# A change to a kernel

A Trainium2 kernel in raw Bass. Each change is traced through the code before it is run; then its result is given, and at the end why.

## The inputs

From the reference program:

~~~python
kernel_name = 'mk_adaln_d2_jaxref_r8_3db664'
~~~

The reference program's inputs, by name, type and shape:

~~~text
L0_attn_x: float32 [32, 256, 128]
L0_attn_Wq: float32 [128, 128]
L0_attn_Wk: float32 [32, 128]
L0_attn_Wv: float32 [32, 128]
L0_attn_Wo: float32 [128, 128]
L0_attn_E: float32 [255, 8]
L0_ffn_Wg: float32 [16, 128]
L0_ffn_W1: float32 [16, 128, 128]
L0_ffn_b1: float32 [16, 128]
L0_ffn_W2: float32 [16, 128, 128]
L0_ffn_b2: float32 [16, 128]
L0_ffn_W3: float32 [16, 128, 128]
L0_ffn_b3: float32 [16, 128]
L0_c: float32 [32, 128]
L0_wmod: float32 [128, 768]
L1_attn_W_in: float32 [512, 128]
L1_attn_conv_w: float32 [256, 1, 4]
L1_attn_conv_b: float32 [256]
L1_attn_W_x: float32 [40, 256]
L1_attn_W_dt: float32 [256, 8]
L1_attn_b_dt: float32 [256]
L1_attn_A_log: float32 [256, 16]
L1_attn_D_param: float32 [256]
L1_attn_W_out: float32 [128, 256]
L1_ffn_weight: float32 [128, 128]
L1_ffn_aux_weight1: float32 [128, 128]
L1_ffn_aux_weight2: float32 [128, 128]
L1_ffn_bias: float32 [128]
L1_c: float32 [32, 128]
L1_wmod: float32 [128, 768]
~~~

## The kernel

This version passes the check below. Parts that the changes do not touch are left out, as marked.

~~~python
from contextlib import ExitStack
import concourse.bass as bass
from concourse import mybir
F32 = mybir.dt.float32
BF16 = mybir.dt.bfloat16
I32 = mybir.dt.int32
ALU = mybir.AluOpType
ACT = mybir.ActivationFunctionType
AX_X = mybir.AxisListType.X
P = 128
B, T, D = 32, 256, 128
PAIRS = B // 2
TOK = 2 * T
TILES = TOK // P
EPS = 1e-5
H, G, HD = 16, 4, 8
QB = 8
NB = T // QB
KROWS = G * HD
QROWS = KROWS + QB * HD
MAX_POS = 128
CHUNKS = 2 * NB // 2
GROUPS = 4
CPG = CHUNKS // GROUPS
BPG = 2 * CPG
PIECES = 4
NE, NG, TOPK, TOPG, ROUTE_SCALE = 16, 4, 4, 2, 2.5
# ... lines 28 to 42 stand in the diff
    ("ffn_w_t", (P, D)), ("ffn_a1", (P, D)), ("ffn_a2", (P, D)), ("ffn_b", (P, 1)),
# ... lines 44 to 50 stand in the diff
        def sb(name, shape, dt=F32):
            return ctx.enter_context(nc.sbuf_tensor(name, shape, dt))
        def sem(name):
            s = ctx.enter_context(nc.semaphore(name))
            sems.append(s)
            return s
        bank = [ctx.enter_context(nc.psum_tensor(f"bank{k}", [P, 512], F32)) for k in range(8)]
        wq_rep = sb("wq_rep", [P, H, QROWS])
        wk_t = sb("wk_t", [P, KROWS])
        wv_t = sb("wv_t", [P, P])
        wo_x = sb("wo_x", [P, G, D])
        wg_t = sb("wg_t", [P, P])
        w1_t = sb("w1_t", [P, NE, P])
        w3_t = sb("w3_t", [P, NE, P])
# ... lines 65 to 71 stand in the diff
        wx_bc = sb("wx_bc", [P, NH, SROWS])
        w_dtx = sb("w_dtx", [P, NH, DI])
        b_dt = sb("b_dt", [P, NH])
        neg_a = sb("neg_a", [P, NH * NS])
        d_par = sb("d_par", [P, NH])
        wout_t = sb("wout_t", [P, NH, D])
        ffn_w = sb("ffn_w", [P, D])
        ffn_b = sb("ffn_b", [P, 1])
        ident = sb("ident", [P, P])
# ... lines 81 to 84 left out
        sel_n = sb("sel_n", [SROWS, 32, P], BF16)
# ... lines 86 to 108 left out
        y_a = sb("y_a", [P, TOK])
# ... lines 110 to 117 left out
        h_b = sb("h_b", [P, TOK])
        y_b = sb("y_b", [P, TOK])
        xn_b = y_b[:, :].rearrange("p (t d) -> p t d", t=TILES)
        st_f = sb("st_f", [P, TILES, 6])
        mv_f = sb("mv_f", [P, TILES, 2])
        sd_f = sb("sd_f", [P, TILES])
        rstd_f = sb("rstd_f", [P, TILES])
        nw_f = sb("nw_f", [P, TILES])
        h_f = sb("h_f", [P, TOK])
        dg = h_f[:, :].rearrange("p (i c) -> p i c", i=BPG)
# ... lines 128 to 133 stand in the diff
        equal = sb("equal", [P, TILES, NE])
        prefix = sb("prefix", [P, TILES, NE])
        top8 = sb("top8", [P, TILES, 8])
        few = sb("few", [P, TILES])
        gmax = sb("gmax", [P, TILES, NG])
# ... lines 139 to 146 stand in the diff
        dt_s = sb("dt_s", [P, NH, TOK])
        dt_x = sb("dt_x", [P, NH, TOK])
# ... lines 149 to 158 stand in the diff
        act_t = cut(CONV + 1024, 1024).rearrange("p (h t) -> p h t", h=NH)
        act_z = cut(CONV + 2048, 1024).rearrange("p (h t) -> p h t", h=NH)
        gz_t = cut(CONV + 3072, 1024).rearrange("p (h t) -> p h t", h=NH)
        sp_e = acc
        sp_l = act_t
        sp_u = act_z
        sp_r = gz_t
        bc_rest = cut(5120, 512)
        da = [cut(k * 1024, 1024).rearrange("p (h t) -> p h t", h=NH) for k in range(2)]
        ring = [cut(2048 + k * 1024, 1024).rearrange("p (h t) -> p h t", h=NH) for k in range(3)]
        spare = probs_t[:, :, :, :].rearrange("p k i c -> p (k i c)")
        ring += [spare[:, k * 1024:(k + 1) * 1024].rearrange("p (h t) -> p h t", h=NH) for k in range(RING - 3)]
        c_s = [cut(5120 + k * 512, 512) for k in range(2)] + [spare[:, 3072 + k * 512:3584 + k * 512] for k in range(2)]
        loaded_late = ctx.enter_context(nc.semaphore("loaded_late"))
        loaded = sem("loaded")
        cleared = sem("cleared")
        g0 = sem("g0")
        s_silu = sem("s_silu")
        s_mod = sem("s_mod")
        s_modv = sem("s_modv")
        s_nega = sem("s_nega")
        s_dtx = sem("s_dtx")
        s_m1 = sem("s_m1")
        s_m1c = sem("s_m1c")
        s_wc = sem("s_wc")
# ... lines 184 to 209 left out
        with nc.Block() as block:
            @block.sync
            def _(sp):
                for name, dst in loads:
                    sp.dma_start(dst, dram[name]).then_inc(loaded, 16)
# ... lines 215 to 220 left out
            def _(pe):
# ... lines 222 to 230 left out
                nc.tensor.matmul(bank[3][:, 0:D], ffn_a1, ffn_w_t, start=True, stop=True).then_inc(s_m1, 1)
                pe.wait_ge(s_m1c, 1)
                nc.tensor.matmul(bank[4][:, 0:D], ffn_m1, ffn_a2, start=True, stop=True).then_inc(s_wc, 1)
            @block.scalar
            def _(act):
                act.wait_ge(loaded, LOADED)
                nc.scalar.activation(c_silu, c_t, ACT.Silu).then_inc(s_silu, 1)
                nc.scalar.activation(neg_a[:, :], neg_a[:, :], ACT.Exp).then_inc(s_nega, 1)
                act.wait_ge(s_dtx, 1)
                for k in range(NH):
                    nc.scalar.activation(w_dtx[:, k, :], bank[1 + k][:, 0:DI], ACT.Copy)
                act.wait_ge(s_m1, 1)
                nc.scalar.activation(ffn_m1, bank[3][:, 0:D], ACT.Copy).then_inc(s_m1c, 1)
                act.wait_ge(s_wc, 1)
                nc.scalar.activation(ffn_w[:, :], bank[4][:, 0:D], ACT.Copy)
# ... lines 246 to 252 stand in the diff
                dve.wait_ge(s_mod, 1)
                n = 0
                for m in range(12):
                    src = bank[0][:, m * B:(m + 1) * B]
                    if m % 6 in (SA, SB):
                        nc.vector.tensor_copy(mod[:, m, :], src)
                    elif m % 6 in (CA, CB):
                        nc.vector.tensor_scalar(mod[:, m, :], src, 1.0, None, ALU.add)
                    else:
                        nc.vector.tensor_scalar(sgn, src, 0.0, 2.0, ALU.is_ge, ALU.mult).then_inc(s_modv, 1)
                        nc.vector.tensor_scalar(mod[:, m, :], src, -1.0, None, ALU.mult).then_inc(s_modv, 1)
# ... lines 264 to 269 left out
                        nc.vector.scalar_tensor_tensor(mod[:, m, :], sgn, -1.0, mod[:, m, :], ALU.add, ALU.mult).then_inc(s_modv, 1)
                        n += 1
                        dve.wait_ge(s_modv, n)
        xa_in, xr_in = sem("xa_in"), sem("xr_in")
        ke_in = [sem(f"ke_in{q}") for q in range(PIECES)]
        a_st, a_mv, a_sd, a_rstd, a_xn, a_tr, a_h = (sem("a_" + n) for n in ("st", "mv", "sd", "rstd", "xn", "tr", "h"))
        b_st, b_mv, b_sd, b_rstd, b_xn, b_tr, b_h = (sem("b_" + n) for n in ("st", "mv", "sd", "rstd", "xn", "tr", "h"))
        a_k, a_kc, a_v, a_vc, a_q, a_qm = (sem("a_" + n) for n in ("k", "kc", "v", "vc", "q", "qm"))
# ... lines 278 to 286 stand in the diff
        s_dtp, s_spr, s_sp1, s_sp2, s_sp3, s_spv, s_dt = (sem("s_" + n) for n in ("dtp", "spr", "sp1", "sp2", "sp3", "spv", "dt"))
        s_bb, s_cb, s_da, s_cs, s_dbx, s_h, s_hc, s_hs, s_late, s_y, s_g, s_yv = (
            sem("s_" + n) for n in ("bb", "cb", "da", "cs", "dbx", "h", "hc", "hs", "late", "y", "g", "yv"))
        a_nw, n_nw, f_nw = sem("a_nw"), sem("n_nw"), sem("f_nw")
        n_st, n_mv, n_sd, n_rstd, n_xn, n_tr, n_h = (sem("n_" + n) for n in ("st", "mv", "sd", "rstd", "xn", "tr", "h"))
        s_hl, s_yl, f_o, f_y, f_back, f_x3, f_m, f_t, f_g, f_x, o_out = (
            sem(n) for n in ("s_hl", "s_yl", "f_o", "f_y", "f_back", "f_x3", "f_m", "f_t", "f_g", "f_x", "o_out"))
        f_st, f_mv, f_sd, f_rstd, f_xn, f_tr, f_h = (sem("f_" + n) for n in ("st", "mv", "sd", "rstd", "xn", "tr", "h"))
        numbers = sorted(s.num for s in sems)
        assert numbers == list(range(numbers[0], numbers[0] + len(sems)))
        def clear_semaphores():
            with nc.Block() as block:
                @block.sync
                def _(sp):
                    sp.sem_clear(range(numbers[0], numbers[-1] + 1))
# ... lines 302 to 308 left out
        LN_F = dict(nw=nw_f, s_nw=f_nw, st=st_f, mv=mv_f, sd=sd_f, rstd=rstd_f, xn=xn_f, h=h_f, s_st=f_st, s_mv=f_mv, s_sd=f_sd,
# ... lines 310 to 314 left out
        def tile(ap, t):
            return ap[:, t * P:(t + 1) * P]
# ... lines 317 to 324 left out
        def ln_std_scalar(act, L):
            act.wait_ge(L["s_mv"], 1)
            nc.scalar.activation(L["sd"][:, :], L["mv"][:, :, 1], ACT.Sqrt, bias=eps_c[:, :]).then_inc(L["s_sd"], 1)
# ... lines 328 to 330 left out
        def ln_root_gpsimd(pool, L):
            v, y, t, n = L["sd"][:, :], L["rstd"][:, :], L["nw"][:, :], 2
            pool.wait_ge(L["s_mv"], 1)
            nc.gpsimd.tensor_scalar(v, L["mv"][:, :, 1], EPS, None, ALU.add).then_inc(L["s_nw"], 1)
            pool.wait_ge(L["s_nw"], 1)
            nc.gpsimd.tensor_scalar(y.bitcast(I32), v.bitcast(I32), -0.5, float(ROOT_SEED), ALU.mult, ALU.add).then_inc(L["s_nw"], 1)
            for k in range(ROOT_STEPS):
                pool.wait_ge(L["s_nw"], n)
                nc.gpsimd.tensor_tensor(t, v, y, ALU.mult).then_inc(L["s_nw"], 1)
                pool.wait_ge(L["s_nw"], n + 1)
                nc.gpsimd.tensor_tensor(t, t, y, ALU.mult).then_inc(L["s_nw"], 1)
                pool.wait_ge(L["s_nw"], n + 2)
                nc.gpsimd.tensor_scalar(t, t, -0.5, 1.5, ALU.mult, ALU.add).then_inc(L["s_nw"], 1)
                pool.wait_ge(L["s_nw"], n + 3)
                nc.gpsimd.tensor_tensor(y, y, t, ALU.mult).then_inc(L["s_rstd"] if k == ROOT_STEPS - 1 else L["s_nw"], 1)
                n += 4
# ... lines 347 to 357 left out
        def ln_out_scalar(act, L, p, shift, scale, src):
            act.wait_ge(L["s_tr"], 1)
            for b in range(2):
                last = nc.scalar.activation(half(L["h"], b), half(src, b), ACT.Identity, bias=scale_of(shift, p, b),
                                            scale=scale_of(scale, p, b))
# ... lines 363 to 382 left out
        def a_keys_scalar(act, after_scores):
# ... lines 384 to 387 left out
            nc.scalar.activation(k_t[:, :], bank[7][0:KROWS, :], ACT.Copy).then_inc(a_kc, 1)
        def a_values_in_scalar(act):
            act.wait_ge(a_v, 1)
            nc.scalar.activation(v_s[:, :, :], tokens(bank[7])[:, :, 0:KROWS], ACT.Copy).then_inc(a_vc, 1)
        def a_spread_sync(sp, b, q):
            n = NB // PIECES
            sp.dma_start(ke[0:KROWS, q * n:(q + 1) * n, :],
                         half(k_t, b).unsqueeze(1).broadcast_to([KROWS, n, T])).then_inc(ke_in[q], 16)
# ... lines 396 to 415 left out
        def a_query_vector(dve, u):
# ... lines 417 to 419 left out
            nc.vector.tensor_tensor(q_st[:, NB * b:NB * (b + 1), h:h + 2, :],
                                    query_bank(u)[0:QROWS, :].rearrange("p (h i a) -> p i h a", h=2, a=QB), m, ALU.mult).then_inc(a_qm, 1)
# ... lines 422 to 426 left out
        def a_chunk_tensor(pe, c, after_f):
            if c < CHUNKS:
                b, i0 = c // (CHUNKS // 2), 2 * (c % (CHUNKS // 2))
                if b:
                    pe.wait_ge(ke_in[i0 // (NB // PIECES)], 16)
# ... lines 432 to 437 left out
                last.then_inc(a_s, 1)
# ... lines 439 to 472 left out
        def a_max_vector(dve, c):
            if c < CHUNKS:
                dve.wait_ge(a_s, c + 1)
                nc.vector.tensor_reduce(nmax[:, 2 * c:2 * c + 2], bank[c % 2][:, :].rearrange("p (k t) -> p k t", k=2),
                                        AX_X, ALU.max, negate=True).then_inc(a_max, 1)
        def a_chunk_vector(dve, c):
            g = group_at(c, VALUES)
            if g is not None:
# ... lines 481 to 486 left out
                nc.vector.tensor_tensor(dg[:, :, :], rinv[:, cols].unsqueeze(2).broadcast_to([P, BPG, G * QB]),
                                        mask_d[:, :].unsqueeze(1).broadcast_to([P, BPG, G * QB]), ALU.mult).then_inc(a_dg, 1)
            g = group_at(c, SCALED)
            if g is not None:
                dve.wait_ge(a_r, g + 1)
                cols = slice(BPG * g, BPG * (g + 1))
                nc.vector.tensor_tensor(ao[:, cols, :, :].rearrange("p i g a -> p (i g a)"), ao_raw[:, :], inverse_bank(g)[:, :],
                                        ALU.mult).then_inc(a_on, 1)
        def a_chunk_scalar(act, c, after_f):
            k = c - 2
            if 0 <= k < CHUNKS:
                if k and k % CPG == 0:
                    act.wait_ge(a_pv, k // CPG)
                elif k == 0 and after_f:
                    act.wait_ge(s_hl, LATE + 1)
                act.wait_ge(a_t, k + 1)
                i0 = 2 * (k % CPG)
                nc.scalar.activation(probs_t[:, :, i0:i0 + 2, :].rearrange("p k i c -> p k (i c)"),
                                     bank[2][:, :].rearrange("p (k c) -> p k c", k=2), ACT.Copy).then_inc(a_tc, 1)
            if c < CHUNKS:
# ... lines 507 to 509 left out
                for k in range(2):
                    i = 2 * c + k
                    last = nc.scalar.activation(probs[:, c % 2, k, :], bank[c % 2][:, k * T:(k + 1) * T], ACT.Exp,
                                                bias=nmax[:, i:i + 1], accum_out=rsum[:, i:i + 1])
                last.then_inc(a_exp, 1)
            g = group_at(c, VALUES)
            if g is not None:
# ... lines 517 to 519 left out
                nc.scalar.activation(ao_raw[:, :], bank[3][:, :], ACT.Copy).then_inc(a_ao, 1)
# ... lines 521 to 534 left out
        def a_end_vector(dve, with_b):
            dve.wait_ge(a_back, 1)
            dve.wait_ge(xr_in, 16)
            if with_b:
                dve.wait_ge(b_x, 1)
            nc.vector.tensor_tensor(x1[:, :, :], x_res[:, :, :], tokens(bank[7]), ALU.add).then_inc(a_res, 1)
        def m_logits_tensor(pe):
            pe.wait_ge(b_h, 1)
            for t in range(TILES):
                last = nc.tensor.matmul(tile(bank[7], t), tile(h_b, t), wg_t[:, :], start=True, stop=True)
            last.then_inc(m_logit, 1)
        def m_logits_scalar(act):
            act.wait_ge(m_logit, 1)
            nc.scalar.activation(gate[:, :, :], tokens(bank[7])[:, :, 0:NE], ACT.Exp, scale=-1.0).then_inc(m_exp, 1)
# ... lines 549 to 556 stand in the diff
            if keep is not None:
                last = nc.scalar.activation(keep[0:SROWS, :], src[0:SROWS, :], ACT.Copy)
            last.then_inc(s_cp, 1)
        def split_first_vector(dve, src, parts, rest, s_cp, s_rest):
            dve.wait_ge(s_cp, 1)
            nc.vector.tensor_tensor(rest[0:SROWS, :], src[0:SROWS, :], parts[:, :], ALU.subtract).then_inc(s_rest, 1)
        def split_next_scalar(act, parts, rest, s_rest, s_mid):
            act.wait_ge(s_rest, 1)
            for k in range(1, PARTS):
                last = nc.scalar.activation(parts[32 * k:32 * k + 32, :], rest[32 * k:32 * k + 32, :], ACT.Copy)
            last.then_inc(s_mid, 1)
        def split_last_vector(dve, parts, rest, s_mid, s_done):
            dve.wait_ge(s_mid, 1)
            nc.vector.tensor_tensor(parts[64:96, :], rest[64:96, :], parts[64:96, :], ALU.subtract).then_inc(s_done, 1)
        ROUTE_STEPS = 21
        def m_route_vector(dve, k):
            if k == 0:
                dve.wait_ge(m_exp, 1)
            else:
                dve.wait_ge(m_ch, k)
# ... lines 577 to 581 left out
            few_e = few[:, :].unsqueeze(2).broadcast_to([P, TILES, NE])
            if k == 0:
                nc.vector.tensor_scalar(gate[:, :, :], gate[:, :, :], 1.0, None, ALU.add).then_inc(m_ch, 1)
            elif k == 1:
                nc.vector.reciprocal(score[:, :, :], gate[:, :, :]).then_inc(m_ch, 1)
            elif k == 2:
                nc.vector.tensor_reduce(gmax[:, :, :], score[:, :, :].rearrange("p t (g k) -> p t g k", g=NG), AX_X,
                                        ALU.max).then_inc(m_ch, 1)
            elif k == 3:
                nc.vector.tensor_tensor(beats[:, :, :, :], other, own, ALU.is_gt)
                nc.vector.tensor_tensor(ties[:, :, :, :], other, own, ALU.is_equal).then_inc(m_ch, 1)
            elif k == 4:
                nc.vector.tensor_tensor(ties[:, :, :, :].rearrange(flat_g), ties[:, :, :, :].rearrange(flat_g),
                                        tie[:, :].unsqueeze(1).broadcast_to([P, TILES, NG * NG]), ALU.mult).then_inc(m_ch, 1)
            elif k == 5:
                nc.vector.tensor_tensor(beats[:, :, :, :], beats[:, :, :, :], ties[:, :, :, :], ALU.add).then_inc(m_ch, 1)
            elif k == 6:
                nc.vector.tensor_reduce(grank[:, :, :], beats[:, :, :, :], AX_X, ALU.add).then_inc(m_ch, 1)
            elif k == 7:
                nc.vector.tensor_scalar(grank[:, :, :], grank[:, :, :], TOPG - 0.5, None, ALU.is_lt).then_inc(m_ch, 1)
            elif k == 8:
                nc.vector.tensor_tensor(masked[:, :, :].rearrange(flat_e, g=NG), score[:, :, :].rearrange(flat_e, g=NG), open_,
                                        ALU.mult).then_inc(m_ch, 1)
            elif k == 9:
                nc.vector.scalar_tensor_tensor(masked[:, :, :].rearrange(flat_e, g=NG), open_, -1.0,
                                               masked[:, :, :].rearrange(flat_e, g=NG), ALU.add, ALU.add).then_inc(m_ch, 1)
            elif k == 10:
                for t in range(TILES):
                    last = nc.vector.max(top8[:, t, :], masked[:, t, :])
                last.then_inc(m_ch, 1)
            elif k == 11:
                nc.vector.tensor_tensor(picked[:, :, :], masked[:, :, :], fourth, ALU.is_gt)
                nc.vector.tensor_tensor(equal[:, :, :], masked[:, :, :], fourth, ALU.is_equal).then_inc(m_ch, 1)
            elif k == 12:
                for t in range(TILES):
                    nc.vector.tensor_tensor_scan(prefix[:, t, :], equal[:, t, :], zero64[:, :], 0.0, ALU.add, ALU.add)
                nc.vector.tensor_reduce(few[:, :], picked[:, :, :], AX_X, ALU.add).then_inc(m_ch, 1)
            elif k == 13:
                nc.vector.tensor_tensor(prefix[:, :, :], prefix[:, :, :], few_e, ALU.add).then_inc(m_ch, 1)
            elif k == 14:
                nc.vector.scalar_tensor_tensor(equal[:, :, :], prefix[:, :, :], TOPK + 0.5, equal[:, :, :], ALU.is_lt,
                                               ALU.mult).then_inc(m_ch, 1)
            elif k == 15:
                nc.vector.tensor_tensor(picked[:, :, :], picked[:, :, :], equal[:, :, :], ALU.add).then_inc(m_ch, 1)
            elif k == 16:
                nc.vector.tensor_tensor(picked[:, :, :], picked[:, :, :], score[:, :, :], ALU.mult).then_inc(m_ch, 1)
            elif k == 17:
                nc.vector.tensor_reduce(few[:, :], picked[:, :, :], AX_X, ALU.add).then_inc(m_ch, 1)
            elif k == 18:
                nc.vector.reciprocal(few[:, :], few[:, :]).then_inc(m_ch, 1)
# ... lines 632 to 680 stand in the diff
        def m_back_tensor(pe):
            pe.wait_ge(b_y, 1)
            back_tensor(y_b, bank[4], b_back)
        def m_end_vector(dve, after_f):
            dve.wait_ge(b_back, 1)
            if after_f:
                dve.wait_ge(o_out, 16)
            nc.vector.tensor_tensor(x_b[:, :, :], x1[:, :, :], tokens(bank[4]), ALU.add).then_inc(b_x, 1)
            dve.wait_ge(b_x, 1)
            ln_stats_vector(dve, LN_S, x_b)
        def s_in_tensor(pe, part):
            pe.wait_ge(n_h, 1)
            for k in (0, 1) if part == 0 else (2, 3):
                nc.tensor.matmul(bank[4 + k][:, :], win_t[:, k * P:(k + 1) * P], h_b[:, :], start=True, stop=True).then_inc(s_xz, 1)
        def s_z_scalar(act, h):
            act.wait_ge(s_xz, NH + h + 1)
            nc.scalar.activation(gz_t[:, h, :], bank[6 + h][:, :], ACT.Tanh, scale=0.5).then_inc(s_z, 1)
        def s_conv_vector(dve, h, part):
            a, x = (ap.rearrange("p (b t) -> p b t", b=2) for ap in (acc[:, h, :], bank[4 + h][:, :]))
            if part == 0:
                dve.wait_ge(s_xz, h + 1)
                nc.vector.tensor_scalar(a, x, conv_w[:, h, KC - 1:KC], None, ALU.mult).then_inc(s_cv, 1)
            for back in (1,) if part == 0 else range(2, KC):
                dve.wait_ge(s_cv, KC * h + back)
                nc.vector.scalar_tensor_tensor(a[:, :, back:], x[:, :, 0:T - back], conv_w[:, h, KC - 1 - back:KC - back],
                                               a[:, :, back:], ALU.mult, ALU.add).then_inc(s_cv, 1)
        def s_conv_scalar(act, h):
            act.wait_ge(s_cv, KC * (h + 1))
            nc.scalar.activation(act_t[:, h, :], acc[:, h, :], ACT.Tanh, bias=conv_b[:, h:h + 1], scale=0.5).then_inc(s_ct, 1)
        def s_half_vector(dve, h):
            dve.wait_ge(s_cv, KC * (h + 1))
            nc.vector.tensor_scalar(act_z[:, h, :], acc[:, h, :], 0.5, conv_b[:, h:h + 1], ALU.mult, ALU.add).then_inc(s_cz, 1)
        def s_gate_vector(dve, h):
            dve.wait_ge(s_cz, h + 1)
            dve.wait_ge(s_ct, h + 1)
            nc.vector.scalar_tensor_tensor(x_conv[:, h, :], act_t[:, h, :], 1.0, act_z[:, h, :], ALU.add, ALU.mult).then_inc(s_xc, 1)
        def s_zgate_vector(dve, h):
            dve.wait_ge(s_z, h + 1)
            nc.vector.scalar_tensor_tensor(z_gate[:, h, :], gz_t[:, h, :], 1.0, bank[6 + h][:, :], ALU.add, ALU.mult).then_inc(s_zg, 1)
# ... lines 720 to 733 left out
        def s_step_scalar(act, h):
            act.wait_ge(s_dtp, h + 1)
            nc.scalar.activation(sp_e[:, h, :], bank[5 + h][:, :], ACT.Abs, bias=b_dt[:, h:h + 1]).then_inc(s_sp1, 1)
        def s_relu_vector(dve, h):
# ... lines 738 to 740 left out
            nc.vector.tensor_scalar(sp_r[:, h, :], bank[5 + h][:, :], b_dt[:, h:h + 1], 0.0, ALU.add, ALU.max).then_inc(s_spr, 1)
        def s_exp_scalar(act):
            act.wait_ge(s_sp1, NH)
            nc.scalar.activation(sp_e[:, :, :], sp_e[:, :, :], ACT.Exp, scale=-1.0).then_inc(s_sp2, 1)
        def s_log_scalar(act):
            act.wait_ge(s_sp2, 1)
            nc.scalar.activation(sp_l[:, :, :], sp_e[:, :, :], ACT.Ln, bias=1.0).then_inc(s_sp3, 1)
        def s_step_vector(dve, k):
            if k == 0:
                dve.wait_ge(s_sp2, 1)
                nc.vector.tensor_scalar(sp_u[:, :, :], sp_e[:, :, :], 1.0, None, ALU.add).then_inc(s_spv, 1)
# ... lines 752 to 759 left out
            else:
                dve.wait_ge(s_spv, 3)
                dve.wait_ge(s_sp3, 1)
                nc.vector.tensor_tensor(dt_s[:, :, :], sp_r[:, :, :], sp_l[:, :, :], ALU.add).then_inc(s_dt, 1)
                dve.wait_ge(s_dt, 1)
                nc.vector.tensor_tensor(dt_x[:, :, :], dt_s[:, :, :], x_conv[:, :, :], ALU.mult).then_inc(s_dt, 1)
# ... lines 766 to 769 left out
        def s_b_tensor(pe, n):
# ... lines 771 to 774 left out
            nc.tensor.matmul(b_bank(n)[:, :], sel_n[:, n, :], bc_parts[:, :], start=True, stop=True).then_inc(s_bb, 1)
        def s_c_tensor(pe, n):
# ... lines 777 to 781 left out
            nc.tensor.matmul(bank[5][:, :], sel_n[:, NS + n, :], bc_parts[:, :], start=True, stop=True).then_inc(s_cb, 1)
# ... lines 783 to 788 left out
        def s_sum_tensor(pe, k, with_scores):
            if k == 0 and with_scores:
                pe.wait_ge(a_ao, GROUPS)
            if k == PAIRS_N - 1:
                pe.wait_ge(s_hl, LATE + 1)
# ... lines 794 to 812 left out
        def s_c_scalar(act, n):
# ... lines 814 to 816 left out
            nc.scalar.activation(c_s[n % len(c_s)], bank[5][:, :], ACT.Copy).then_inc(s_cs, 1)
        def s_input_vector(dve, n, with_scores):
# ... lines 819 to 828 left out
            nc.vector.tensor_tensor(ring[n % RING], dt_x[:, :, :], b_bank(n)[:, :].unsqueeze(1).broadcast_to([P, NH, TOK]),
                                    ALU.mult).then_inc(s_dbx, 1)
        def s_scan_vector(dve, n):
# ... lines 832 to 837 left out
            nc.vector.tensor_tensor_scan(r, da[n % 2].rearrange("p h t -> p (h t)"), r, 0.0, ALU.mult,
                                         ALU.add).then_inc(s_h if n < NS - LATE else s_late, 1)
        def s_read_gpsimd(pool, n):
            late = n - (NS - LATE)
            if late < 0:
                pool.wait_ge(s_h, n + 1)
                pool.wait_ge(s_cs, n + 1)
            else:
                pool.wait_ge(s_late, late + 1)
            r = ring[n % RING]
            nc.gpsimd.tensor_tensor(r, r, c_s[n % len(c_s)].unsqueeze(1).broadcast_to([P, NH, TOK]),
                                    ALU.mult).then_inc(s_hc if late < 0 else s_hl, 1)
            if n % 2 and n // 2 in ADDED:
                if late < 0:
                    pool.wait_ge(s_hc, n + 1)
                else:
                    pool.wait_ge(s_hl, late + 1)
                nc.gpsimd.tensor_tensor(ring[(n - 1) % RING], ring[(n - 1) % RING], r, ALU.add).then_inc(s_hs if late < 0 else s_hl, 1)
        def s_end_vector(dve, h):
            dve.wait_ge(s_yl, 1)
            nc.vector.scalar_tensor_tensor(z_gate[:, h, :], z_gate[:, h, :], 0.5, bank[2 + h][:, :], ALU.mult, ALU.mult).then_inc(s_g, 1)
            dve.wait_ge(s_g, h + 1)
            nc.vector.scalar_tensor_tensor(z_gate[:, h, :], x_conv[:, h, :], d_par[:, h:h + 1], z_gate[:, h, :],
                                           ALU.mult, ALU.add).then_inc(s_yv, 1)
# ... lines 862 to 872 left out
        def f_res_vector(dve):
            dve.wait_ge(f_back, 1)
            nc.vector.tensor_tensor(x_b[:, :, :], x_b[:, :, :], tokens(bank[3]), ALU.add).then_inc(f_x3, 1)
            dve.wait_ge(f_x3, 1)
            ln_stats_vector(dve, LN_F, x_b)
        def f_mix_tensor(pe):
            pe.wait_ge(f_h, 1)
            nc.tensor.matmul(bank[3][:, :], ffn_w[:, :], h_f[:, :], start=True, stop=True).then_inc(f_m, 1)
        def f_mix_scalar(act):
            act.wait_ge(f_m, 1)
            nc.scalar.activation(y_f[:, :], bank[3][:, :], ACT.Tanh, bias=ffn_b[:, :]).then_inc(f_t, 1)
# ... lines 884 to 891 left out
        def f_end_vector(dve):
            dve.wait_ge(f_back, 2)
            nc.vector.tensor_tensor(x_b[:, :, :], x_b[:, :, :], tokens(bank[3]), ALU.add).then_inc(f_x, 1)
# ... lines 895 to 1026 left out
        SPLIT0 = ROUTE0 + -(-ROUTE_STEPS // ROUTE_IN)
# ... lines 1028 to 1044 left out
        def start_scalar(act, n, ps, pn):
            if ps is not None and n < len(TAIL):
                a_chunk_scalar(act, TAIL[n], False)
            if pn is not None and n == 1:
                a_values_in_scalar(act)
            if ps is not None:
                if n == BESIDE["end"]:
                    a_end_scalar(act, ps)
                if n == BESIDE["add"]:
                    ln_std_scalar(act, LN_B)
                if n == BESIDE["turned"]:
                    ln_out_scalar(act, LN_B, ps, SB, CB, bank[7])
# ... lines 1057 to 1065 stand in the diff
                    a_chunk_vector(dve, TAIL[n])
                if n == BESIDE["add"]:
                    a_end_vector(dve, pb is not None)
                    dve.wait_ge(a_res, 1)
                    ln_stats_vector(dve, LN_B, x1)
# ... lines 1071 to 1080 stand in the diff
                m_route_vector(dve, k)
        def turn(ps, pn, pb, pf, further_loads=()):
            slots = range(SLOTS)
            scan = range(NS if ps is not None or pb is not None or pn is not None else 0)
            with nc.Block() as block:
                @block.sync
                def _(sp):
                    if pn is not None:
                        sp.dma_start(x_a[:, :, :], x_pair(pn)).then_inc(xa_in, 16)
                    for name, dst in further_loads:
                        sp.dma_start(dst, dram[name]).then_inc(loaded_late, 16)
                    if ps is not None:
                        sp.dma_start(x_res[:, :, :], x_pair(ps)).then_inc(xr_in, 16)
# ... lines 1094 to 1101 stand in the diff
                        if ps is not None:
                            sp.wait_ge(a_s, CHUNKS)
# ... lines 1104 to 1109 stand in the diff
                    if pf is not None:
# ... lines 1111 to 1120 stand in the diff
                        ln_root_gpsimd(pool, LN_S)
                    if pb is not None:
                        for n in range(NS - LATE):
                            s_read_gpsimd(pool, n)
                @block.tensor
                def _(pe):
                    if pb is not None:
                        m_up_tensor(pe, 0)
                    for slot in slots:
# ... lines 1130 to 1138 stand in the diff
                        if ps is not None and chunk_of(slot) is not None:
                            a_chunk_tensor(pe, chunk_of(slot), pf is not None)
                        if pb is not None and slot < NE:
                            m_expert_tensor(pe, slot)
                    for n in scan:
                        if pn is not None and n < LONE:
                            a_query_tensor(pe, n, ps is not None)
                        if n == 0:
                            if pb is not None:
                                s_b_tensor(pe, 1)
                            start_tensor(pe, 0, ps, pn)
                        if pb is not None and n + 2 < NS:
# ... lines 1151 to 1217 left out
        with nc.Block() as block:
            @block.sync
            def _(sp):
                sp.wait_ge(loaded_late, LOADED_LATE)
# ... lines 1222 to 1228 left out
def kernel(**inputs):
# ... lines 1230 to 1232 left out
    f = {k: np.asarray(v) for k, v in inputs.items()}
    one = np.float32
    def cols(w):
        return w.transpose(2, 0, 1).reshape(w.shape[2], -1)
    def halves(w):
        return w.reshape(NH, P, -1).transpose(1, 0, 2).reshape(P, -1)
    wq = f["L0_attn_Wq"].reshape(H, HD, D)
    wo = f["L0_attn_Wo"].reshape(D, G, H // G, HD)
    wo_x = np.zeros((H // G, G, HD, G, D), one)
    for g in range(G):
        wo_x[:, g, :, g, :] = wo[:, g].transpose(1, 2, 0)
# ... lines 1244 to 1250 stand in the diff
    mask_q = np.zeros((QROWS, G, QB), one)
    for r in rows:
        if r < KROWS:
            mask_q[r, r // HD, :] = (1.0 / HD) ** 0.5
        else:
            mask_q[r, :, (r - KROWS) // HD] = (1.0 / HD) ** 0.5
    ha = np.arange(P)
    mask_d = ((ha[:, None] // QB // (H // G) == np.arange(G * QB)[None, :] // QB)
              & (ha[:, None] % QB == np.arange(G * QB)[None, :] % QB)).astype(one)
    sel_r = (ha[:, None] // QB % (H // G) == np.arange(P)[None, :] // 32).astype(one)
    j = np.arange(NG)
    tie = np.tile((j[None, :] < j[:, None]).astype(one).reshape(1, -1), (P, 1))
    bf16 = mybir.dt.np(BF16)
    sel_n = np.repeat((np.arange(SROWS)[:, None] % 32 == np.arange(32)[None, :]), P, axis=1).astype(bf16)
    arrays = {
        "x": f["L0_attn_x"], "wq_rep": np.tile(wq.transpose(2, 0, 1), (1, 1, QROWS // HD)), "wk_t": f["L0_attn_Wk"].T,
        "wv_t": np.tile(f["L0_attn_Wv"].T, (1, P // KROWS)), "wo_x": wo_x, "e_shift": e_shift,
        "wg_t": np.tile(f["L0_ffn_Wg"].T, (1, P // NE)), "w1_t": cols(f["L0_ffn_W1"]), "w3_t": cols(f["L0_ffn_W3"]),
        "w2_t": cols(f["L0_ffn_W2"]), "b1_c": f["L0_ffn_b1"].T, "b3_c": f["L0_ffn_b3"].T, "b2_r": b2,
        "c_t": np.concatenate([f["L0_c"].T, f["L1_c"].T], 1), "wmod": np.concatenate([f["L0_wmod"], f["L1_wmod"]], 1),
        "win_t": f["L1_attn_W_in"].T, "conv_w": halves(f["L1_attn_conv_w"][:, 0, :]), "conv_b": halves(f["L1_attn_conv_b"][:, None]),
        "wx_bc": halves(np.tile(w_x[DTR:].T, (1, PARTS))), "wx_dt": w_x[:DTR], "wdt_t": f["L1_attn_W_dt"].T,
        "b_dt": halves(f["L1_attn_b_dt"][:, None]), "a_log": halves(f["L1_attn_A_log"]), "d_par": halves(f["L1_attn_D_param"][:, None]),
        "wout_t": halves(f["L1_attn_W_out"].T), "ffn_w_t": f["L1_ffn_weight"].T, "ffn_a1": f["L1_ffn_aux_weight1"],
        "ffn_a2": f["L1_ffn_aux_weight2"], "ffn_b": f["L1_ffn_bias"][:, None], "ident": np.eye(P, dtype=one),
        "mask_q": mask_q, "mask_d": mask_d, "sel_r": sel_r, "tie": tie, "sel_n": sel_n,
    }
    nc = bacc.Bacc("TRN2", target_bir_lowering=False, num_devices=1)
    dram, given = {}, {}
    for name, shape in IN_SHAPES:
        v = np.ascontiguousarray(arrays[name].reshape(shape))
# ... lines 1282 to 1287 stand in the diff
~~~

## The check

Each version is built for the chip and then run in the instruction-level simulator with its race detector on. The run must end, and the outputs must be finite and agree with the reference within bounds. A version can fail by a data race, a semaphore race, a deadlock, NaN or inf, wrong values, a read of memory that it has not written, or a refusal by the build. The simulator fills memory that was never written with NaN and refuses most reads of bytes that still belong to an earlier tile.

## Change 1, to the kernel above

~~~diff
--- before.py
+++ after.py
@@ -28,15 +28,17 @@
 DI, NH, NS, DTR, KC = 256, 2, 16, 8, 4
 PARTS = 3
 SROWS = PARTS * 32
+WROWS = 32
 LATE = 2
 RING = 6
+WB = 3
 ROOT_SEED = 0x5F3759DF
 ROOT_STEPS = 3
 SA, CA, GA, SB, CB, GB = range(6)
 IN_SHAPES = [
     ("x", (PAIRS, TOK, D)), ("wq_rep", (P, H * QROWS)), ("wk_t", (P, KROWS)), ("wv_t", (P, P)),
     ("wo_x", (P, G * D)), ("e_shift", (QB * HD, NB * T)), ("wg_t", (P, P)), ("w1_t", (P, NE * P)),
-    ("w3_t", (P, NE * P)), ("w2_t", (P, NE * P)), ("b1_c", (P, NE)), ("b3_c", (P, NE)), ("b2_r", (SROWS, D)),
+    ("w3_t", (P, NE * P)), ("w2_t", (P, NE * P)), ("b1_c", (P, NE)), ("b3_c", (P, NE)), ("b2_r", (WROWS, D)),
     ("c_t", (P, 2 * B)), ("wmod", (P, 2 * 6 * D)), ("win_t", (P, 2 * DI)), ("conv_w", (P, NH * KC)),
     ("conv_b", (P, NH)), ("wx_bc", (P, NH * SROWS)), ("wx_dt", (DTR, DI)), ("wdt_t", (DTR, DI)),
     ("b_dt", (P, NH)), ("a_log", (P, NH * NS)), ("d_par", (P, NH)), ("wout_t", (P, NH * D)),
@@ -44,7 +46,7 @@
     ("ident", (P, P)), ("mask_q", (QROWS, G * QB)), ("mask_d", (P, G * QB)), ("sel_r", (P, P)),
     ("tie", (P, NG * NG)), ("sel_n", (SROWS, 32 * P)),
 ]
-def build(nc, dram, out):
+def build(nc, dram, out, w_rows_d):
     ctx = ExitStack()
     with ctx:
         sems = []
@@ -65,7 +67,8 @@
         w2_t = sb("w2_t", [P, NE, P])
         b1_c = sb("b1_c", [P, NE])
         b3_c = sb("b3_c", [P, NE])
-        b2_r = sb("b2_r", [SROWS, D])
+        b1_h = sb("b1_h", [P, NE])
+        b2_r = sb("b2_r", [WROWS, D])
         win_t = sb("win_t", [P, 2 * DI])
         conv_w = sb("conv_w", [P, NH, KC])
         conv_b = sb("conv_b", [P, NH])
@@ -128,6 +131,8 @@
         y_f = sb("y_f", [P, TOK])
         xn_f = y_f[:, :].rearrange("p (t d) -> p t d", t=TILES)
         gate = sb("gate", [P, TILES, NE])
+        w_bc = [sb("w_bc0", [P, TOK])[:, :], y_b[:, :], y_a[:, :]]
+        w_half = h_f[0:WROWS, :]
         score = sb("score", [P, TILES, NE])
         masked = sb("masked", [P, TILES, NE])
         picked = sb("picked", [P, TILES, NE])
@@ -139,8 +144,7 @@
         beats = sb("beats", [P, TILES, NG, NG])
         ties = sb("ties", [P, TILES, NG, NG])
         grank = sb("grank", [P, TILES, NG])
-        we96 = sb("we96", [P, TILES, SROWS])
-        w_parts = sb("w_parts", [SROWS, TOK], BF16)
+        we96 = sb("we96", [P, TILES, WROWS])
         bc_parts = sb("bc_parts", [SROWS, TOK], BF16)
         x_conv = sb("x_conv", [P, NH, TOK])
         z_gate = sb("z_gate", [P, NH, TOK])
@@ -149,10 +153,8 @@
         work = sb("work", [P, 6 * 1024])
         def cut(lo, n):
             return work[:, lo:lo + n]
-        th = [cut(2048 + k * 512, 512) for k in range(2)]
         zh = [cut(5120 + k * 512, 512) for k in range(2)]
-        uh = [cut(3072 + k * 512, 512) for k in range(2)]
-        w_rest = h_f[:, :]
+        uh = [cut(2048 + k * 512, 512) for k in range(2)]
         w_rows = ao_raw[:, :]
         CONV = 512
         acc = cut(CONV, 1024).rearrange("p (h t) -> p h t", h=NH)
@@ -246,7 +248,7 @@
             @block.vector
             def _(dve):
                 dve.wait_ge(loaded, LOADED)
-                nc.vector.tensor_scalar(b1_c[:, :], b1_c[:, :], 0.5, None, ALU.mult)
+                nc.vector.tensor_scalar(b1_h[:, :], b1_c[:, :], 0.5, None, ALU.mult)
                 nc.vector.tensor_scalar(conv_b[:, :], conv_b[:, :], 0.5, None, ALU.mult)
                 dve.wait_ge(s_nega, 1)
                 nc.vector.tensor_scalar(neg_a[:, :], neg_a[:, :], -1.0, None, ALU.mult)
@@ -278,9 +280,9 @@
         a_s, a_max, a_exp, a_t, a_tc, a_pv, a_ao, a_inv, a_dg, a_r, a_on = (
             sem("a_" + n) for n in ("s", "max", "exp", "t", "tc", "pv", "ao", "inv", "dg", "r", "on"))
         a_wo, a_y, a_back, a_res = (sem("a_" + n) for n in ("wo", "y", "back", "res"))
-        m_logit, m_exp, m_ch, m_wt, m_cp, m_rest, m_mid, m_parts = (
-            sem("m_" + n) for n in ("logit", "exp", "ch", "wt", "cp", "rest", "mid", "parts"))
-        m_h1, m_h3, m_wb, m_tz, m_u, m_a, m_b, m_hh, m_w2 = (sem("m_" + n) for n in ("h1", "h3", "wb", "tz", "u", "a", "b", "hh", "w2"))
+        m_logit, m_exp, m_ch, m_wt, m_cp, m_out = (sem("m_" + n) for n in ("logit", "exp", "ch", "wt", "cp", "out"))
+        m_h1, m_h3, m_u, m_t, m_g, m_a, m_hh, m_w2 = (sem("m_" + n) for n in ("h1", "h3", "u", "t", "g", "a", "hh", "w2"))
+        m_in = [sem(f"m_in{k}") for k in range(WB)]
         b_y, b_back, b_x = sem("b_y"), sem("b_back"), sem("b_x")
         s_xz, s_z, s_zg, s_cv, s_cz, s_ct, s_xc, s_bc, s_bcc, s_bcr, s_bcm, s_bcp = (
             sem("s_" + n) for n in ("xz", "z", "zg", "cv", "cz", "ct", "xc", "bc", "bcc", "bcr", "bcm", "bcp"))
@@ -549,8 +551,24 @@
         def m_route_tensor(pe):
             pe.wait_ge(m_ch, ROUTE_STEPS)
             for t in range(TILES):
-                last = nc.tensor.transpose(tile(bank[7], t)[0:SROWS, :], we96[:, t, :], ident[:, :])
+                last = nc.tensor.transpose(tile(bank[7], t)[0:WROWS, :], we96[:, t, :], ident[:, :])
             last.then_inc(m_wt, 1)
+        def m_rows_scalar(act):
+            act.wait_ge(m_wt, 1)
+            nc.scalar.activation(w_half, bank[7][0:WROWS, :], ACT.Copy, scale=0.5)
+            nc.scalar.activation(w_rows[0:WROWS, :], bank[7][0:WROWS, :], ACT.Copy).then_inc(m_cp, 1)
+        def m_store_sync(sp):
+            sp.wait_ge(m_cp, 1)
+            sp.dma_start(w_rows_d, w_half[0:NE, :]).then_inc(m_out, 16)
+            sp.wait_ge(m_out, 16)
+            for e in range(WB):
+                m_fetch_sync(sp, e)
+            for e in range(WB):
+                sp.wait_ge(m_in[e], 16)
+        def m_fetch_sync(sp, e):
+            if e >= WB:
+                sp.wait_ge(m_g, e - WB + 1)
+            sp.dma_start(w_bc[e % WB], w_rows_d[e:e + 1, :].broadcast_to([P, TOK])).then_inc(m_in[e % WB], 16)
         def split_first_scalar(act, src, keep, parts, ready, s_cp):
             act.wait_ge(ready, 1)
             last = nc.scalar.activation(parts[:, :], src[0:SROWS, :], ACT.Copy)
@@ -632,49 +650,46 @@
             elif k == 19:
                 nc.vector.tensor_scalar(few[:, :], few[:, :], ROUTE_SCALE, None, ALU.mult).then_inc(m_ch, 1)
             else:
-                for part in range(PARTS):
-                    last = nc.vector.tensor_tensor(we96[:, :, 32 * part:32 * part + NE], picked[:, :, :], few_e, ALU.mult)
-                last.then_inc(m_ch, 1)
+                nc.vector.tensor_tensor(we96[:, :, 0:NE], picked[:, :, :], few_e, ALU.mult).then_inc(m_ch, 1)
+        def gate_bank(e):
+            return bank[4 if e % 2 == 0 else 6]
         def m_up_tensor(pe, e):
+            if e >= 2:
+                pe.wait_ge(m_hh, e - 1)
+            nc.tensor.matmul(gate_bank(e)[:, :], w1_t[:, e, :], h_b[:, :], start=True, stop=True).then_inc(m_h1, 1)
             if e:
-                pe.wait_ge(m_tz, e)
-            nc.tensor.matmul(bank[4][:, :], w1_t[:, e, :], h_b[:, :], start=True, stop=True).then_inc(m_h1, 1)
-            if e:
-                pe.wait_ge(m_u, e)
+                pe.wait_ge(m_a, e)
             nc.tensor.matmul(bank[5][:, :], w3_t[:, e, :], h_b[:, :], start=True, stop=True).then_inc(m_h3, 1)
         def m_down_tensor(pe, e):
             pe.wait_ge(m_hh, e + 1)
             nc.tensor.matmul(bank[7][:, :], w2_t[:, e, :], zh[e % 2], start=False, stop=(e == NE - 1)).then_inc(m_w2, 1)
-        def m_weight_tensor(pe, e):
-            if e == 0:
-                nc.tensor.matmul(bank[7][:, :], b2_r[:, :], w_rows[0:SROWS, :], start=True, stop=False)
-            else:
-                pe.wait_ge(m_hh, e)
-            nc.tensor.matmul(bank[6][:, :], sel_n[:, e, :], w_parts[:, :], start=True, stop=True).then_inc(m_wb, 1)
+        def m_bias_tensor(pe):
+            nc.tensor.matmul(bank[7][:, :], b2_r[:, :], w_rows[0:WROWS, :], start=True, stop=False)
         def m_expert_tensor(pe, e):
+            if e + 1 < NE:
+                m_up_tensor(pe, e + 1)
             if e:
                 m_down_tensor(pe, e - 1)
-            if e + 1 < NE:
-                m_up_tensor(pe, e + 1)
         def m_expert_scalar(act, e):
-            act.wait_ge(m_h1, e + 1)
-            if e >= 2:
-                act.wait_ge(m_w2, e - 1)
-            nc.scalar.activation(th[e % 2], bank[4][:, :], ACT.Tanh, bias=b1_c[:, e:e + 1], scale=0.5)
-            nc.scalar.activation(zh[e % 2], bank[4][:, :], ACT.Identity, bias=b1_c[:, e:e + 1], scale=0.5).then_inc(m_tz, 1)
             act.wait_ge(m_h3, e + 1)
             if e >= 2:
-                act.wait_ge(m_b, e - 1)
+                act.wait_ge(m_a, e - 1)
             nc.scalar.activation(uh[e % 2], bank[5][:, :], ACT.Identity, bias=b3_c[:, e:e + 1]).then_inc(m_u, 1)
+            act.wait_ge(m_u, e + 1)
+            nc.scalar.activation(bank[5][:, :], gate_bank(e)[:, :], ACT.Tanh, bias=b1_h[:, e:e + 1], scale=0.5).then_inc(m_t, 1)
+        def m_expert_gpsimd(pool, e):
+            pool.wait_ge(m_u, e + 1)
+            if e >= WB:
+                pool.wait_ge(m_in[e % WB], 16 * (e // WB))
+            nc.gpsimd.tensor_tensor(uh[e % 2], uh[e % 2], w_bc[e % WB], ALU.mult).then_inc(m_g, 1)
         def m_expert_vector(dve, e):
-            dve.wait_ge(m_tz, e + 1)
-            nc.vector.scalar_tensor_tensor(zh[e % 2], th[e % 2], 1.0, zh[e % 2], ALU.add, ALU.mult).then_inc(m_a, 1)
-            dve.wait_ge(m_u, e + 1)
+            dve.wait_ge(m_t, e + 1)
+            dve.wait_ge(m_g, e + 1)
+            if e >= 2:
+                dve.wait_ge(m_w2, e - 1)
+            nc.vector.scalar_tensor_tensor(zh[e % 2], bank[5][:, :], 1.0, uh[e % 2], ALU.add, ALU.mult).then_inc(m_a, 1)
             dve.wait_ge(m_a, e + 1)
-            nc.vector.tensor_tensor(zh[e % 2], zh[e % 2], uh[e % 2], ALU.mult).then_inc(m_b, 1)
-            dve.wait_ge(m_wb, e + 1)
-            dve.wait_ge(m_b, e + 1)
-            nc.vector.tensor_tensor(zh[e % 2], zh[e % 2], bank[6][:, :], ALU.mult).then_inc(m_hh, 1)
+            nc.vector.scalar_tensor_tensor(zh[e % 2], gate_bank(e)[:, :], b1_c[:, e:e + 1], zh[e % 2], ALU.add, ALU.mult).then_inc(m_hh, 1)
         def m_end_scalar(act, p):
             act.wait_ge(m_w2, NE)
             gate_scalar(bank[7], y_b, p, GB, b_y)
@@ -1057,9 +1072,7 @@
                 if n == BESIDE["logits"]:
                     m_logits_scalar(act)
                 if n == SPLIT0:
-                    split_first_scalar(act, bank[7], w_rows, w_parts, m_wt, m_cp)
-                if n == SPLIT0 + 2:
-                    split_next_scalar(act, w_parts, w_rest, m_rest, m_mid)
+                    m_rows_scalar(act)
         def start_vector(dve, n, ps, pb):
             if ps is not None:
                 if n < len(TAIL):
@@ -1071,10 +1084,6 @@
                 if n == BESIDE["norm"]:
                     ln_inverse_vector(dve, LN_B)
                     ln_norm_vector(dve, LN_B, x1)
-                if n == SPLIT0 + 1:
-                    split_first_vector(dve, bank[7], w_parts, w_rest, m_cp, m_rest)
-                if n == SPLIT0 + 2:
-                    split_last_vector(dve, w_parts, w_rest, m_mid, m_parts)
         def route_vector(dve, n, part):
             k = ROUTE_IN * (n - ROUTE0) + part
             if 0 <= k < ROUTE_STEPS:
@@ -1094,8 +1103,17 @@
                     if pf is not None:
                         sp.wait_ge(f_x, 1)
                         sp.dma_start(out[pf].rearrange("(t q) d -> q t d", q=P), x_b[:, :, :]).then_inc(o_out, 16)
+                    if pb is not None:
+                        for e in range(WB, 10):
+                            m_fetch_sync(sp, e)
                     if ps is not None:
-                        for q in range(PIECES):
+                        sp.wait_ge(a_s, CHUNKS // 2 // PIECES)
+                        a_spread_sync(sp, 1, 0)
+                    if pb is not None:
+                        for e in range(10, NE):
+                            m_fetch_sync(sp, e)
+                    if ps is not None:
+                        for q in range(1, PIECES):
                             sp.wait_ge(a_s, CHUNKS // 2 // PIECES * (q + 1))
                             a_spread_sync(sp, 1, q)
                     if pn is not None:
@@ -1104,6 +1122,8 @@
                         sp.wait_ge(a_kc, 1)
                         for q in range(PIECES):
                             a_spread_sync(sp, 0, q)
+                    if ps is not None:
+                        m_store_sync(sp)
                     for q in range(PIECES):
                         if ps is not None or pn is not None:
                             sp.wait_ge(ke_in[q], 16 if ps is None or pn is None else 32)
@@ -1111,10 +1131,13 @@
                         sp.wait_ge(o_out, 16)
                 @block.gpsimd
                 def _(pool):
-                    if pf is not None:
-                        for n in range(NS - LATE, NS):
-                            s_read_gpsimd(pool, n)
-                        ln_root_gpsimd(pool, LN_F)
+                    for slot in range(NE):
+                        if pf is not None and slot in (1, 2):
+                            s_read_gpsimd(pool, NS - LATE + slot - 1)
+                        if pb is not None:
+                            m_expert_gpsimd(pool, slot)
+                        if pf is not None and slot == 8:
+                            ln_root_gpsimd(pool, LN_F)
                     if pn is not None:
                         ln_root_gpsimd(pool, LN_A)
                     if pb is not None:
@@ -1130,9 +1153,9 @@
                         if pf is not None:
                             projection_tensor(pe, slot)
                         if pb is not None:
-                            if slot < NE:
-                                m_weight_tensor(pe, slot)
-                            else:
+                            if slot == 0:
+                                m_bias_tensor(pe)
+                            if slot >= NE:
                                 prepare_tensor(pe, slot - PREP0, pn is not None)
                         if pn is not None:
                             next_tensor(pe, slot - PREP0, pb is not None)
@@ -1244,7 +1267,7 @@
     i, a, k = np.arange(NB), np.arange(QB), np.arange(T)
     dist = np.clip(QB * i[None, :, None] + a[:, None, None] - k[None, None, :], 1 - MAX_POS, MAX_POS - 1) + MAX_POS - 1
     e_shift = f["L0_attn_E"][dist].transpose(0, 3, 1, 2)
-    b2 = np.zeros((SROWS, D), one)
+    b2 = np.zeros((WROWS, D), one)
     b2[:NE] = f["L0_ffn_b2"]
     w_x = f["L1_attn_W_x"]
     rows = np.arange(QROWS)
@@ -1282,6 +1305,7 @@
         given[f"in_{name}"] = v
         dram[name] = nc.dram_tensor(f"in_{name}", shape, BF16 if name == "sel_n" else F32, kind="ExternalInput").ap()
     out = nc.dram_tensor("out", (PAIRS, TOK, D), F32, kind="ExternalOutput").ap()
-    build(nc, dram, out)
+    w_rows_d = nc.dram_tensor("w_rows_d", (NE, TOK), F32, kind="Internal").ap()
+    build(nc, dram, out, w_rows_d)
     r = run(nc, [given], core_ids=[0])
     return r.results[0]["out"].reshape(B, T, D)
~~~

### Trace

1. Diff, in order.
- Constants: `WROWS = 32`, `WB = 3`; `b2_r` shrinks from 96 to 32 rows; `build` takes `w_rows_d`.
- SBUF: new `b1_h`, `w_bc = [w_bc0, y_b, y_a]`, `w_half` over `h_f[0:32]`; `we96` narrows to 32; `w_parts`, `th`, `w_rest` go; `uh` moves to work 2048..3071.
- Setup: half bias goes to `b1_h`, `b1_c` stays whole.
- Semaphores: `m_out`, `m_t`, `m_g`, `m_in[0..2]` added; `m_wb`, `m_tz`, `m_b`, `m_rest`, `m_mid`, `m_parts` removed.
- New `m_rows_scalar`, `m_store_sync`, `m_fetch_sync`; the route's last step writes `we96[:, :, 0:NE]`.
- Expert loop: gate in bank 4 or 6, up in bank 5, Tanh result back in bank 5, weights multiplied by gpsimd into `uh`.
- Split calls leave `start_scalar` and `start_vector`.
- Turn: fetches 3..9, first key spread, fetches 10..15, other spreads, then `m_store_sync`; the gpsimd late reads move into the slot loop.
- Host: a (32, D) `b2` and an Internal DRAM tensor (16, 512).

2. Expert arithmetic. `uh = (h3+b3)*w/2`, bank 5 = `tanh((h1+b1)/2)`, then `zh = (tanh+1)*uh`, then `(h1+b1)*zh`. This is silu(h1+b1)*(h3+b3)*w. `b1_h` is half of `b1_c`, and `w_half` carries scale 0.5. `w_rows` stays unscaled for the bias matmul. Values are right.

3. Can PE overwrite bank 5 while ACT or VectorE uses it? Up(1) waits `m_a` >= 1, that is expert 0's read of the Tanh result. Up(15) waits 15. ACT's in-place use: Identity reads bank 5 and increments `m_u`, ACT waits `m_u` >= e+1, then Tanh writes. VectorE waits `m_t` >= e+1. Closed.

4. Gate banks. Up(2) into bank 4 waits `m_hh` >= 1, expert 0's final read; up(3) into bank 6 waits 2; up(15) into bank 6 waits 14, expert 13. Tanh reads the gate bank before `m_t`, and VectorE reads it after `m_t`. No collision.

5. `uh` and `zh` reuse. ACT for e=2 waits `m_a` >= 1, so `uh[0]` has been read by expert 0; for e=15 it waits 14. VectorE for e=2 waits `m_w2` >= 1, so down(0) has read `zh[0]`. Gpsimd waits `m_u`, VectorE waits `m_g`. Each VectorE operand has one PSUM tensor at most, and gpsimd touches only SBUF. Legal.

6. Does the reordered PE loop deadlock by itself? In trip 1, PE does up(2), needing `m_hh` >= 1 and `m_a` >= 2. Expert 1's `m_a` needs `m_h3` >= 2, given in trip 0, and no `m_w2`. In trip 2, up(3) needs `m_a` >= 3, which needs `m_w2` >= 1, given by down(0) in trip 1. The last trip has only down(14). The cycle is absent.

7. Gpsimd late reads at slots 1 and 2 now follow expert 0 and expert 1. Consumers wait `s_hl` >= 3. `s_sum_tensor(PAIRS_N - 1)` does so inside `projection_tensor`. If that fell before PE's trip 0 the engines would block. The slot assignment is on left-out lines; this stays open without a finding.

8. Work overlap: late n=14 uses ring[2] at 4096..5119, n=15 uses ring[3] in `spare`. `uh` at 2048..3071 and `zh` from 5120 miss both. `ao_raw` as `w_rows`: the bias matmul precedes up(1) on PE, matmuls complete in order, and ACT waits `m_h3` >= 2. Fine.

9. Fetches inside a turn with `pb`. Fetch 3 waits `m_g` >= 1, when gpsimd has finished reading `w_bc[0]`; fetch 15 waits 13, expert 12's read. Gpsimd for e=3 waits `m_in[0]` >= 16, for e=15 waits 80. The increments on `m_in[0]` come from 3, 6, 9, 12, 15: five, total 80. `m_in[1]` and `m_in[2]` get four each, total 64. Fetch 6 waits `m_g` >= 4, and gpsimd's expert 3 had waited for fetch 3, so only one is in flight per semaphore. The counts presume `m_in` starts the turn at 0, as `clear_semaphores` over the whole `sems` range gives; `m_g` and the others restart likewise.

10. Now `m_store_sync` in the same Block, when `ps` and `pb` both exist, the steady state. `m_out` is used once: 16, sound. Then `m_fetch_sync(sp, 0..2)` posts 16 more to each `m_in`. These bring `m_in` from 80, 64, 64 to 96, 80, 80. The following line is `sp.wait_ge(m_in[e], 16)`. Is the value still below 16 then? `m_cp` follows the routing on VectorE, behind expert 15, whose `m_g` wait follows gpsimd's `m_in[0]` >= 80. So `m_in[0]` is already 80 when SP reaches the wait.

11. The wait for 16 passes at once, with fetches 0..2 in flight. Is there another wait on them in the Block? Gpsimd waits on `m_in` only for fetches 3..15. SP then waits `ke_in[q]`, where the code does switch between 16 and 32, and `o_out`. Neither counts these fetches. The Trainium skill's DMA page says DMAs through the same engine or queue are not ordered, and only the full semaphore increment shows landing, so the spreads' semaphores do not cover them either. In a turn without `pb` the value starts at 0 and 16 is right; the first `ps` turn therefore works.

12. Consequences. The range clear that follows includes `m_in[0..2]`, and the last +16 on each is not ordered before it. An increment landing late would leave 16 in the next turn, meeting gpsimd's wait for fetch 3 early. Also, gpsimd experts 0..2 of the next turn skip the `m_in` wait (`e >= WB` fails) and read `w_bc` with nothing ordering them after the DMA writes.

13. Remaining: the WAR on `w_bc[0]` by fetch 0 is covered by the chain in step 10. `w_half` over `h_f` is read by a store awaited on `m_out`. `we96` columns 16..31 have their clearing on unprinted lines. The DRAM row readers 3..15 are all awaited by gpsimd before the next store.

14. Forecast: the unordered increment against the clear occurs in every steady turn and comes before the unordered gpsimd read of `w_bc`. The semaphore race should be reported first, the data race second; the open point of step 7 ranks below both.

Verdict before the run: it fails with a semaphore race (chance of passing: 8 in 100).

### Result

The version failed with a semaphore race.

~~~text
SemaphoreRace: SP (I-3163) clears semaphore 167:m_in0 from 96 to 0 but is not ordered after these increments of it, which may then land after it:
  SP (I-1439) (incremented it to 96)
~~~

## Trying a fix

Steps 10 to 12 hold: `m_in0` reaches 96 by fetch 0 (I-1439), unawaited before clear I-3163. The end wait must count 96, 80, 80. Separately, `f_x` precedes fetch 3 on SP, yet needs `ln_root_gpsimd(pool, LN_F)` behind expert 3's wait for it: a deadlock.

~~~diff
--- before.py
+++ after.py
@@ -558,5 +558,5 @@
             nc.scalar.activation(w_half, bank[7][0:WROWS, :], ACT.Copy, scale=0.5)
             nc.scalar.activation(w_rows[0:WROWS, :], bank[7][0:WROWS, :], ACT.Copy).then_inc(m_cp, 1)
-        def m_store_sync(sp):
+        def m_store_sync(sp, with_b):
             sp.wait_ge(m_cp, 1)
             sp.dma_start(w_rows_d, w_half[0:NE, :]).then_inc(m_out, 16)
@@ -565,5 +565,5 @@
                 m_fetch_sync(sp, e)
             for e in range(WB):
-                sp.wait_ge(m_in[e], 16)
+                sp.wait_ge(m_in[e], 16 * len(range(e, NE, WB)) if with_b else 16)
         def m_fetch_sync(sp, e):
             if e >= WB:
@@ -1101,7 +1101,4 @@
                     if ps is not None:
                         sp.dma_start(x_res[:, :, :], x_pair(ps)).then_inc(xr_in, 16)
-                    if pf is not None:
-                        sp.wait_ge(f_x, 1)
-                        sp.dma_start(out[pf].rearrange("(t q) d -> q t d", q=P), x_b[:, :, :]).then_inc(o_out, 16)
                     if pb is not None:
                         for e in range(WB, 10):
@@ -1113,4 +1110,7 @@
                         for e in range(10, NE):
                             m_fetch_sync(sp, e)
+                    if pf is not None:
+                        sp.wait_ge(f_x, 1)
+                        sp.dma_start(out[pf].rearrange("(t q) d -> q t d", q=P), x_b[:, :, :]).then_inc(o_out, 16)
                     if ps is not None:
                         for q in range(1, PIECES):
@@ -1124,5 +1124,5 @@
                             a_spread_sync(sp, 0, q)
                     if ps is not None:
-                        m_store_sync(sp)
+                        m_store_sync(sp, pb is not None)
                     for q in range(PIECES):
                         if ps is not None or pn is not None:
~~~

The three fetch increments now precede SP's end, hence the clear, and the next turn's reads of `w_bc`. Fetches no longer wait for `f_x`; the output store still precedes the later spreads, and its printed waiter `m_end_vector` follows the experts. The risk is slot placement on left-out lines: the late reads at slots 1 and 2, or chunk 16 against spread 0, could still block, and `y_a` or `y_b` could have another user. Chance of passing: 77 in 100.

The patched version passed the check.

The patched version passed in the simulator; it was not run on a chip. The patch cures the race, as SP's waits on `m_in` now count to the last fetch. The `f_x` hunk was not run alone, so its deadlock is not proven; the cause stated it flatly, though the path to `f_x` is partly left out. The store for `pf` gives up its early place. "its printed waiter `m_end_vector`" is incomplete: SP itself waits `o_out`.

## Why change 1 failed

A clear must be ordered after every earlier increment of its semaphore, which the message itself asks for here. Before the change no weight rows came by DMA: a matmul spread them into bank 6 and VectorE waited `m_wb`.

A chip can be harmed. The Trainium skill's DMA page says that only the full increment shows that data has landed. Experts 0 to 2 of the next turn read `w_bc` without a wait, and a late increment would survive the clear.

The second rule: a wait at the head of a queue must not depend on work that needs a later entry of that queue. Before the change no expert waited for a DMA, so SP could wait `f_x` first.

The trace in hindsight. The forecast was right. Steps 10 and 11 decided it: 80 plus 16 gives 96, against a wait for 16.

Step 14 is likely false in "occurs in every steady turn": with `pf` and `pb`, SP waits `f_x` before fetch 3, so such a turn likely stalls before `m_store_sync`. Step 9 counted the fetches and missed that wait in front of them; step 7 asked only about `s_hl`.

Step 10 rested its order through VectorE on left-out lines; fetch 6's `m_g` wait alone puts `m_in[0]` at 16 or more. Step 7's doubt about the late reads is settled for the checker by the patched version, which keeps that loop. Step 12's unordered read of `w_bc` is absent there, since the full waits cover it.

To carry over. When a semaphore already counts DMAs earlier in the same block, recount each later wait from that total before the clear. When waited-for DMAs are added to a queue, also trace every wait standing ahead of them back to the engine that needs those DMAs.
